# A change to a kernel

A Trainium2 kernel in Tile for eight cores. Each change is traced through the code before it is run; then its result is given, and at the end why.

## The inputs

From the reference program:

~~~python
kernel_name = 'mk_xattn_seq_d2_seqx_r8_a01c1d'
~~~

The reference program's inputs, by name, type and shape, before any split over the cores:

~~~text
x: bfloat16 [2, 512, 128]
ctx_768: bfloat16 [2, 154, 96]
L0_xattn_Wq: bfloat16 [128, 128]
L0_xattn_bq: bfloat16 [128]
L0_xattn_Wk: bfloat16 [96, 128]
L0_xattn_bk: bfloat16 [128]
L0_xattn_Wv: bfloat16 [96, 128]
L0_xattn_bv: bfloat16 [128]
L0_xattn_Wo: bfloat16 [128, 128]
L0_xattn_bo: bfloat16 [128]
L0_xattn_ln_g: bfloat16 [128]
L0_xattn_ln_b: bfloat16 [128]
L0_xattn_W1: bfloat16 [128, 512]
L0_xattn_b1: bfloat16 [512]
L0_xattn_W2: bfloat16 [512, 128]
L0_xattn_b2: bfloat16 [128]
L1_xattn_Wq1: bfloat16 [128, 1024]
L1_xattn_Wk1: bfloat16 [128, 1024]
L1_xattn_Wv1: bfloat16 [128, 1024]
L1_xattn_Wo1: bfloat16 [1024, 128]
L1_xattn_bo1: bfloat16 [128]
L1_xattn_Wq2: bfloat16 [128, 1024]
L1_xattn_Wk2: bfloat16 [96, 1024]
L1_xattn_Wv2: bfloat16 [96, 1024]
L1_xattn_Wo2: bfloat16 [1024, 128]
L1_xattn_bo2: bfloat16 [128]
L1_xattn_Wp: bfloat16 [128, 1024]
L1_xattn_bp: bfloat16 [1024]
L1_xattn_Wf: bfloat16 [512, 128]
L1_xattn_bf: bfloat16 [128]
L1_xattn_g1: bfloat16 [128]
L1_xattn_b1: bfloat16 [128]
L1_xattn_g2: bfloat16 [128]
L1_xattn_b2: bfloat16 [128]
L1_xattn_g3: bfloat16 [128]
L1_xattn_b3: bfloat16 [128]
~~~

## The kernel

This version passes the check below. Parts that the changes do not touch are left out, as marked.

~~~python
import numpy as np
import ml_dtypes
from concourse import mybir
import concourse.bass as bass
AF = mybir.ActivationFunctionType
OP = mybir.AluOpType
BF = mybir.dt.bfloat16
F32 = mybir.dt.float32
P = 128
SAFE_LO, SAFE_HI = 1e-30, 1e30
EXPSET = "natural_log_exp_and_others"
GELUSET = "gelu_and_others"
def input_shard_spec():
    return {
        "x": ("core_a", ("core_b", "hbm"), None),
        "ctx_768": ("core_a", None, None),
        "L1_xattn_Wq1": (None, ("core_a", "core_b", "hbm")),
        "L1_xattn_Wk1": (None, ("core_a", "core_b", "hbm")),
        "L1_xattn_Wq2": (None, ("core_b", "hbm")),
        "L1_xattn_Wk2": (None, ("core_b", "hbm")),
        "L1_xattn_Wv2": (None, ("core_b", "hbm")),
    }
def _consts():
    p = np.arange(P)
    bd = (p[:, None] // 32 == p[None, :] // 32).astype(np.float32)
    h = np.arange(16)
    live = (p[:, None] % 32 < 26)
    m0 = ((p[:, None] // 32 == h[None, :] // 4) & live).astype(np.float32)
    m2 = ((p[:, None] // 32 == h[None, :] % 4) & live).astype(np.float32)
    mj = ((p[:, None] // 8) % 4 == np.arange(4)[None, :]).astype(np.float32)
    hm = (p[:, None] // 8 == h[None, :]).astype(np.float32)
    return np.concatenate([bd, m0, m2, mj, hm], axis=1).astype(ml_dtypes.bfloat16)
def _ind4():
    ind4 = np.zeros((4, 4, P))
    for c in range(4):
        ind4[c, c] = 1
    return ind4.reshape(4, 512).astype(ml_dtypes.bfloat16)
def kernel(tc, ins, outs):
# ... lines 39 to 49 left out
    with (
# ... lines 51 to 55 left out
        tc.psum_pool(name="pm", bufs=2) as pm,
        tc.psum_pool(name="po", bufs=2) as po,
        tc.psum_pool(name="pss", bufs=2) as pss,
    ):
        def after(inst, first):
            tc.add_manual_dep(inst.ins, first.ins.name,
                              mybir.DependencyInfo(mybir.DependencyClass.NoSync, mybir.DependencyReason.DATA),
                              reason="order")
        def wt(name, shape, src, eng):
            t = wp.tile(shape, BF, name=name)
            last[0] = eng.dma_start(out=t[:], in_=src)
            if eng is nc.gpsimd:
                after(last[0], idi)
            return t
        last = [None]
        def row(src, n=1):
            return src[:].rearrange("(a f) -> a f", a=n)
        zero = wp.tile([P, 8], BF, name="zero")
        seen = wp.tile([P, 2, 8], BF, name="seen")
        nc.vector.memset(zero[:], 0.0)
        zf = wp.tile([P, P], BF, name="zf")
        nc.vector.memset(zf[:], 0.0)
        def fill(t, n, prev):
            for _ in range(n):
                if t.dtype == BF:
                    m = nc.tensor.transpose(t, zf[:], zf[:])
                else:
                    m = nc.tensor.matmul(t, lhsT=zf[:], rhs=zf[:], start=True, stop=True)
                if prev is not None:
                    after(m, prev)
            return m
        seent = pm.tile([P, P], F32, tag="m", name="seenp")
        seenp = seent[0:1, 0:1]
        sni = nc.tensor.matmul(seenp, lhsT=zero[:, 0:1], rhs=zero[:, bass.ds(slot0, 1)], start=True, stop=True)
        ident_t = wp.tile([P, P], BF, name="ident")
        nc.vector.memset(ident_t[:], 0.0)
        vlist = [("bq", L0), ("bv", L0), ("ln_g", L0), ("ln_b", L0),
                 ("g1", L1), ("b1", L1), ("g2", L1), ("b2", L1), ("g3", L1), ("b3", L1)]
        vc = wp.tile([P, len(vlist)], BF, name="vc")
        bqd = nc.gpsimd.dma_start(out=vc[:, 0:1], in_=L0("bq")[:].rearrange("(p a) -> p a", a=1))
        idi = nc.gpsimd.affine_select(out=ident_t[:], in_=ident_t[:], compare_op=OP.not_equal, fill=1.0, base=0,
                                      pattern=[[-1, P]], channel_multiplier=1)
        ident = ident_t[:]
        after(idi, bqd)
        mj16 = wp.tile([P, 4, 4], F32, name="mj16")
        nc.vector.memset(mj16[:], 1.0)
        for base, sign in ((0, -1), (7, 1)):
            sel = nc.gpsimd.affine_select(out=mj16[:], in_=mj16[:], compare_op=OP.is_ge, fill=0.0, base=base,
                                          pattern=[[8 * sign, 4], [32 * sign, 4]], channel_multiplier=-sign)
            after(sel, idi)
            idi = sel
        col = {(n, f is L0): i for i, (n, f) in enumerate(vlist)}
        rows = wp.tile([1, 5, P], BF, name="rows")
        rlist = [("bo", L0), ("b2", L0), ("bo1", L1), ("bo2", L1), ("bf", L1)]
        roff = {n: i for i, (n, f) in enumerate(rlist)}
        def vload(n, f, eng):
            i = col[(n, f is L0)]
            last[0] = eng.dma_start(out=vc[:, i:i + 1], in_=f(n)[:].rearrange("(p a) -> p a", a=1))
            if eng is nc.gpsimd:
                after(last[0], idi)
        def rload(n, f, eng):
            last[0] = eng.dma_start(out=rows[:, roff[n], :], in_=row(f(n)))
        sp, act, gp = nc.sync, nc.scalar, nc.gpsimd
        cx = wt("cx", [77, 2, 96], ins["ctx_768"][0].rearrange("(p two) f -> p two f", two=2), sp)
        x0 = wt("x0", [P, P], ins["x"][0], act)
        wk0 = wt("wk0", [96, P], L0("Wk")[:, :], sp)
        wq0 = wt("wq0", [P, P], L0("Wq")[:, :], act)
        cst = wt("cst", [P, 180], ctab[:, :], sp)
        tables = {"last": nc.scalar.preload_act_table_set(EXPSET)}
        after(tables["last"], last[0])
        wv0 = wt("wv0", [96, P], L0("Wv")[:, :], sp)
        wk2 = wt("wk2", [96, 256], L1("Wk2")[:, :], sp)
        wv2 = wt("wv2", [96, 256], L1("Wv2")[:, :], sp)
        vload("ln_b", L0, gp)
        b1r = wt("b1r", [4, P], row(L0("b1"), 4), gp)
        ind4 = wt("ind4", [4, 512], itab[:, :], gp)
        wo0 = wt("wo0", [P, P], L0("Wo")[:, :], gp)
        vload("bv", L0, gp)
        rload("bo", L0, gp)
        after(last[0], idi)
        vload("ln_g", L0, gp)
        gpl = last[0]
        vload("g1", L1, sp)
        wq2 = wt("wq2", [P, 256], L1("Wq2")[:, :], sp)
        wq1 = wt("wq1", [P, P], L1("Wq1")[:, :], sp)
        wk1 = wt("wk1", [P, P], L1("Wk1")[:, :], sp)
        w1 = wt("w1", [P, 512], L0("W1")[:, :], sp)
        rload("b2", L0, sp)
        w2 = wt("w2", [P, 4, P], L0("W2").rearrange("(c p) f -> p c f", p=P), sp)
        vload("b1", L1, sp)
        wv1 = wt("wv1", [P, 1024], L1("Wv1")[:, :], sp)
        wo1 = wt("wo1", [P, 8, P], L1("Wo1").rearrange("(c p) f -> p c f", p=P), sp)
        rload("bo1", L1, sp)
        vload("g2", L1, sp)
        vload("b2", L1, sp)
        wo2 = wt("wo2", [P, 8, P], L1("Wo2").rearrange("(c p) f -> p c f", p=P), sp)
        rload("bo2", L1, sp)
        vload("g3", L1, sp)
        vload("b3", L1, sp)
        wpp = wt("wpp", [P, 1024], L1("Wp")[:, :], sp)
        bpr = wt("bpr", [4, 2, P], L1("bp").rearrange("(a c f) -> c a f", a=2, c=4), sp)
        wf = wt("wf", [P, 4, P], L1("Wf").rearrange("(c p) f -> p c f", p=P), sp)
        rload("bf", L1, sp)
        bd = cst[:, 0:P]
        m0 = cst[:, 128:144]
        m2 = cst[:, 144:160]
        mj = cst[:, 160:164]
        hm = cst[:, 164:180]
        ones = wp.tile([1, P], BF, name="ones")
        onesc = wp.tile([P, 1], BF, name="onesc")
        nc.vector.memset(onesc[:], 1.0)
        nc.vector.memset(ones[:], 1.0)
        eps = wp.tile([P, 1], F32, name="eps")
        nc.vector.memset(eps[:], 1e-5)
        mhalf = wp.tile([P, 1], F32, name="mhalf")
        nc.vector.memset(mhalf[:], -0.5)
        v0m = ap.tile([P, 16, 9], BF, name="v0m")
        v0l = ap.tile([P, 16, 9], BF, name="v0l")
        vo = ap.tile([P, 16, 65], BF, name="vo")
        ctxT = ap.tile([96, 160], BF, name="ctxT")
        KM, KL, VM, VL, XW = 0, 512, 640, 900, 965
        xco = ap.tile([P, XW], BF, name="xco")
        vmo = xco[:, VM:VL].rearrange("p (h d) -> p h d", d=65)
        vlo = xco[:, VL:XW]
        nc.vector.memset(ctxT[:, 154:160], 0.0)
        nc.vector.memset(v0m[:, :, 8:9], 1.0)
        nc.vector.memset(vmo[:, :, 64:65], 1.0)
        nc.vector.memset(vlo[:, 64:65], 1.0)
        nc.vector.memset(vo[:, :, 64:65], 1.0)
        def misc(shape, dt=F32, nm="m"):
            return pm.tile(shape, dt, tag="m", name=nm)
        def rowbias(ps, n, start, stop):
            nc.tensor.matmul(ps, lhsT=ones[:, 0:ps.shape[0]], rhs=rows[:, roff[n], :], start=start, stop=stop)
        def c_(n, l0=False):
            i = col[(n, l0)]
            return vc[:, i:i + 1]
        nc.vector.tensor_copy(seen[:, 0, 0:1], zero[:, bass.ds(slotv, 1)])
        after(nc.gpsimd.tensor_copy(seen[:, 1, 0:1], zero[:, bass.ds(slotp, 1)]), gpl)
        fill(seent[:], 9, sni)
        tcx = misc([96, 2, 80], BF, nm="tcx")
        for i in range(2):
            tci = nc.tensor.transpose(tcx[:, i, 0:77], cx[:, i, :], ident[0:77, 0:77])
        nc.vector.tensor_copy(ctxT[:, 0:154].rearrange("p (a b) -> p a b", a=2), tcx[:, :, 0:77])
        tx = misc([P, P], BF, nm="tx")
        fill(tx[:], 1, tci)
        txi = nc.tensor.transpose(tx[:], x0[:], ident)
        xT = ap.tile([P, P], BF, name="xT")
        xti = nc.vector.tensor_copy(xT[:], tx[:])
        ctxl4 = ap.tile([96, 4, 32], BF, name="ctxl4")
        ctxL = ctxl4[:].rearrange("p a b -> p (a b)")
        kpm = [pss.tile([P, P], F32, tag="s", name="kpm") for _ in range(2)]
        kpl = po.tile([P, P], F32, tag="o", name="kpl")
        qps = po.tile([P, P], F32, tag="o", name="qps")
        fill(kpm[0][:], 1, txi)
        for t in kpm:
            kpi = nc.tensor.matmul(t[:], lhsT=wk0[:], rhs=ctxT[:, 0:128], start=True, stop=True)
        qpi = nc.tensor.matmul(qps[:], lhsT=wq0[:], rhs=xT[:], start=True, stop=True)
        after(qpi, kpi)
        kli = nc.tensor.matmul(kpl[:], lhsT=wk0[:], rhs=ctxT[:, 128:160].unsqueeze(1).broadcast_to([96, 4, 32]),
                               start=True, stop=True)
        after(kli, qpi)
        qpi = kli
        mjf = ap.tile([P, 4], F32, name="mjf")
        after(nc.vector.tensor_reduce(mjf[:], mj16[:], axis=mybir.AxisListType.X, op=OP.add), xti)
        kb = [ap.tile([P, 3, P], BF, name="kb0"), ap.tile([P, 1, P], BF, name="kb1")]
        kbi = nc.vector.tensor_tensor(kb[0][:], kpm[0][:].unsqueeze(1).broadcast_to([P, 3, P]),
                                      mjf[:, 0:3].unsqueeze(2).broadcast_to([P, 3, P]), op=OP.mult)
        nc.scalar.activation(kb[1][:, 0, :], kpm[1][:], AF.Copy, scale=mjf[:, 3:4])
        q0 = ap.tile([P, P], BF, name="q0")
        nc.scalar.activation(q0[:], qps[:], AF.Identity, bias=c_("bq", True))
        k0l = ap.tile([P, P], BF, name="k0l")
        k0l4 = ap.tile([P, 4, P], BF, name="k0l4")
        kli = nc.vector.tensor_tensor(k0l[:], kpl[:], bd, op=OP.mult)
        after(kli, kbi)
        kli = nc.vector.tensor_tensor(k0l4[:], k0l[:].unsqueeze(1).broadcast_to([P, 4, P]),
                                      mj.unsqueeze(2).broadcast_to([P, 4, P]), op=OP.mult)
        sc0 = float(8 ** -0.5)
        el = ap.tile([P, 512], BF, name="el")
        e0 = ap.tile([P, 4, 512], BF, name="e0")
        vps = misc([P, 2, P], nm="vps")
        fi = fill(vps[:, 0, :], 6, qpi)
        def scores0(gq, prev):
            s = pss.tile([P, 2, 4, P], F32, tag="s", name="s")
            for j in range(4):
                for u in range(2):
                    g = gq * 2 + u
                    lhsT = kb[0][32 * g:32 * g + 32, j, :] if j < 3 else kb[1][32 * g:32 * g + 32, 0, :]
                    s0i = nc.tensor.matmul(s[:, u, j, :], lhsT=lhsT, rhs=q0[32 * g:32 * g + 32, :],
                                           start=True, stop=True, tile_position=(32 * g, 0))
                    after(s0i, prev)
            tables["last"] = nc.scalar.activation(e0[:, 2 * gq:2 * gq + 2, :].rearrange("p u f -> p (u f)"),
                                                  s[:].rearrange("p u b f -> p (u b f)"), AF.Exp, scale=sc0)
            return s0i
        s0i = scores0(0, fi)
        sl = po.tile([P, 4, P], F32, tag="o", name="sl")
        s0i = fill(sl[:, 0, :], 3, s0i)
        for j in range(4):
            sli = nc.tensor.matmul(sl[:, j, :], lhsT=k0l4[:, j, :], rhs=q0[:], start=True, stop=True)
            after(sli, s0i)
        nc.scalar.activation(el[:], sl[:].rearrange("p a b -> p (a b)"), AF.Exp, scale=sc0)
        s0i = scores0(1, sli)
        for t, v in ((ctxl4[:], ctxT[:, 128:160].unsqueeze(1).broadcast_to([96, 4, 32])), (v0l[:, :, 8:9], m0.unsqueeze(2))):
            after(nc.vector.tensor_copy(t, v), kli)
        after(nc.tensor.matmul(vps[:, 0, :], lhsT=ctxT[:, 0:128], rhs=wv0[:], start=True, stop=True), sli)
        nc.tensor.matmul(vps[:, 1, :], lhsT=ctxL, rhs=wv0[:], start=True, stop=True)
        nc.vector.tensor_copy(v0m[:, :, 0:8], vps[:, 0, :].rearrange("p (h d) -> p h d", h=16))
        nc.vector.tensor_tensor(v0l[:, :, 0:8], vps[:, 1, :].rearrange("p (h d) -> p h d", h=16),
                                m0.unsqueeze(2).broadcast_to([P, 16, 8]), op=OP.mult)
        k2 = ap.tile([P, 2, 160], BF, name="k2")
        t = misc([P, 2, 160], nm="k2ps")
        for i in range(2):
            k2i = nc.tensor.matmul(t[:, i, :], lhsT=wk2[:, i * P:(i + 1) * P], rhs=ctxT[:], start=True, stop=True)
            after(k2i, s0i)
        nc.vector.tensor_copy(k2[:], t[:])
        t = misc([P, 2, 4, 64], nm="v2ps")
        v2p = [nc.tensor.matmul(t[:, 0], lhsT=ctxT[:, 0:128], rhs=wv2[:], start=True, stop=True),
               nc.tensor.matmul(t[:, 1], lhsT=ctxL, rhs=wv2[:], start=True, stop=True)]
        acts = [nc.scalar.copy(vmo[:, :, 0:64], t[:, 0])]
        for j in range(4):
            js = slice(32 * j, 32 * j + 32)
            acts.append(nc.scalar.copy(vlo[js, 0:64], t[js, 1, j, :]))
        wT = ap.tile([P, 4, P], BF, name="wT")
        def wturn(a, ws, pe=None, dve=None):
            t = misc([P, 2, P], BF, nm="wTp")
            for i, w in enumerate(ws):
                tr = nc.tensor.transpose(t[:, i, :], w, ident)
                if pe is not None:
                    after(tr, pe)
            ev = (nc.vector.tensor_copy if dve is not None else nc.scalar.copy)(wT[:, a:a + 2, :], t[:])
            if dve is None:
                acts.append(ev)
            if dve is not None:
                after(ev, dve)
            return tr
        wk1g = wp.tile([P, P], BF, name="wk1g")
        wki = nc.gpsimd.tensor_scalar(wk1g[:], wk1[:], scalar1=c_("g1"), scalar2=None, op0=OP.mult)
        after(wki, gpl)
        w1g = wp.tile([P, 512], BF, name="w1g")
        nc.gpsimd.tensor_scalar(w1g[:], w1[:], scalar1=c_("ln_g", True), scalar2=None, op0=OP.mult)
        wt2 = wturn(2, (wq2[:, 0:P], wq2[:, P:2 * P]))
        for a in acts:
            after(a, tables["last"])
            tables["last"] = a
        identf = wp.tile([P, P], F32, name="identf")
        after(nc.vector.tensor_copy(identf[:], ident), kli)
        o0 = po.tile([P, 16, 9], F32, tag="o", name="o0")
        fill(o0[:].rearrange("p a b -> p (a b)")[:, 0:P], 7, k2i)
        terms = [(e0, h, h) for h in range(8)] + [(el, j, slice(j, 16, 4)) for j in range(4)] + [(e0, h, h) for h in range(8, 16)]
        o0i = None
        for n, (t, k, h) in enumerate(terms):
            prev = o0i
            lhsT = el[:, k * P:(k + 1) * P] if t is el else e0[:, k // 4, (k % 4) * P:(k % 4 + 1) * P]
            o0i = nc.tensor.matmul(o0[:, h, :], lhsT=lhsT, rhs=(v0l if t is el else v0m)[:, h, :],
                                   start=(n == 0), stop=(n == len(terms) - 1), skip_group_check=True)
            if prev is not None:
                after(o0i, prev)
            if n == 11:
                after(v2p[0], o0i)
                after(v2p[1], v2p[0])
                after(wt2, v2p[1])
                o0i = wt2
        rall = ap.tile([P, 48, 1], F32, name="rall")
        r0 = rall[:, 0:16]
        nc.vector.reciprocal(r0, o0[:, :, 8:9])
        a0 = ap.tile([P, P], BF, name="a0")
        nc.vector.tensor_tensor(a0[:].rearrange("p (h d) -> p h d", h=16), o0[:, :, 0:8],
                                r0.broadcast_to([P, 16, 8]), op=OP.mult)
        hpst = [pss.tile([P, 8, P], F32, tag="s", name="hps") for _ in range(2)]
        hbi = o0i
        for hps, ks in zip(hpst, ((0, 1), (1, 4))):
            hb = [nc.tensor.matmul(hps[:, 0:ks[1] - ks[0], :], lhsT=b1r[:], rhs=ind4[:, P * ks[0]:P * ks[1]], start=True, stop=False,
                                   skip_group_check=True)]
            for k in range(*ks):
                hb.append(nc.tensor.matmul(hps[:, k - ks[0], :], lhsT=w1[:, k * P:(k + 1) * P], rhs=c_("ln_b", True).broadcast_to([P, P]),
                                           start=False, stop=False, skip_group_check=True))
            for m in hb[:2] if ks[0] == 0 else hb[:1]:
                after(m, hbi)
                hbi = m
        ta = misc([P, P], BF, nm="ta")
        tai = nc.tensor.transpose(ta[:], a0[:], ident)
        after(tai, hbi)
        aT = ap.tile([P, P], BF, name="aT")
        ati = nc.vector.tensor_scalar(aT[:], ta[:], scalar1=c_("bv", True), scalar2=None, op0=OP.add)
        ops = po.tile([P, P], F32, tag="o", name="ops")
        rbi = nc.tensor.matmul(ops[:], lhsT=ones[:], rhs=rows[:, roff["bo"], :], start=True, stop=False)
        after(rbi, tai)
        opi = nc.tensor.matmul(ops[:], lhsT=aT[:], rhs=wo0[:], start=False, stop=True)
        wturn(0, (wq1[:], wk1g[:]), tai, ati)
        dve_last, zti = [None], [None]
        hti, mvi, hni, tpi = [None], [None], [None], [None]
        def layernorm_T(src, gname, bname, l0, tag, then_gelu, keep=None, mid=None, tp=None, z=None, hold=None, root=None):
            st = dp.tile([P, 6], F32, name="st", tag="st")
            mv = dp.tile([P, 2], F32, name="mv", tag="mv")
            nc.vector.bn_stats(st[:], src)
            mvi[0] = nc.vector.bn_aggr(mv[:], st[:])
            lv = dp.tile([P, 1], F32, name="lv", tag="lv")
            rs = dp.tile([P, 1], F32, name="rs", tag="rs")
            if root is not None:
                dve_last[0] = nc.vector.tensor_scalar(lv[:], mv[:, 1:2], scalar1=1e-5, scalar2=None, op0=OP.add)
                root.tensor_tensor(rs[:], lv[:], mhalf[:], op=OP.pow)
            else:
                ln = nc.scalar.activation(lv[:], mv[:, 1:2], AF.Ln, bias=eps[:])
                ex = nc.scalar.activation(rs[:], lv[:], AF.Exp, scale=-0.5)
            if tables and root is None:
                after(ln, tables["last"])
                tables["last"] = ex
                if then_gelu:
                    tables["last"] = nc.scalar.preload_act_table_set(GELUSET)
                    after(tables["last"], ex)
            if keep is not None:
                kpi_ = nc.vector.tensor_copy(keep, src)
                after(kpi_, mvi[0] if root is None else dve_last[0])
                src = keep
                dve_last[0] = kpi_
            if mid is not None:
                mid()
            hn = dp.tile([P, P], BF, name="hn", tag="hn")
            if hold is not None:
                hold = dve_last[0]
            hni[0] = nc.vector.tensor_scalar(hn[:], src, scalar1=mv[:, 0:1], scalar2=rs[:], op0=OP.subtract, op1=OP.mult)
            if hold is not None:
                after(hni[0], hold)
            if tp is None:
                tp = misc([P, P], BF, nm="tp")
            tpi[0] = nc.tensor.transpose(tp[:], hn[:], ident)
            if z is not None:
                zti[0] = nc.vector.tensor_copy(z, tp[:])
                if gname is None:
                    hti[0] = zti[0]
                    return None
            hT = ap.tile([P, P], BF, name="hT" + tag)
            hti[0] = nc.vector.tensor_scalar(hT[:], tp[:], scalar1=c_(gname, l0), scalar2=c_(bname, l0),
                                             op0=OP.mult, op1=OP.add)
            return hT
        fps = po.tile([P, P], F32, tag="o", name="fps")
        xo = ap.tile([P, P], F32, name="xo")
        fpi = [None]
        def residual0():
            after(nc.vector.tensor_tensor(xo[:], ops[:], x0[:], op=OP.add), mvi[0])
            after(nc.tensor.matmul(fps[:], lhsT=ones[:], rhs=rows[:, roff["b2"], :], start=True, stop=False), mps_last[0])
            fpi[0] = nc.tensor.matmul(fps[:], lhsT=identf[:], rhs=xo[:], start=False, stop=False)
        mps, mps_last = [], [None]
        for u in range(2):
            t = misc([P, P], nm="mps")
            mpi = nc.tensor.matmul(t[:], lhsT=wT[64 * u:64 * u + 64, 0, :], rhs=wT[64 * u:64 * u + 64, 1, :],
                                   start=True, stop=True, tile_position=(64 * u, 0))
# ... lines 402 to 404 left out
        for m in hb[1:]:
            after(m, mpi)
            mpi = m
        fill(hpst[0][:, 4, :], 6, mpi)
        zT0 = ap.tile([P, P], BF, name="zT0")
        layernorm_T(ops[:], None, None, True, "0", True, None, residual0, None, zT0[:])
        mo = ap.tile([P, 2 * P], BF, name="mo")
        for u in range(2):
            after(nc.vector.tensor_copy(mo[:, u * P:(u + 1) * P], mps[u][:]), mvi[0])
        mall = ap.tile([P, 8, 2 * P], BF, name="mall")
# ... lines 415 to 418 left out
        tp1 = misc([P, P], BF, nm="tp")
        fill(tp1[:], 4, tpi[0])
        hg = ap.tile([P, 4, P], BF, name="hg")
        for k in range(4):
            hmm = nc.tensor.matmul(hpst[k > 0][:, k - (k > 0), :], lhsT=w1g[:, k * P:(k + 1) * P], rhs=zT0[:], start=False,
                                   stop=(k in (0, 3)), skip_group_check=True)
        for a, b in ((0, 1), (1, 3), (3, 4)):
            gl = nc.scalar.activation(hg[:, a:b, :], hpst[a > 0][:, a - (a > 0):b - (a > 0), :], AF.Gelu)
            after(gl, tables["last"])
            tables["last"] = gl
        tables["last"] = nc.scalar.preload_act_table_set(EXPSET)
        after(tables["last"], gl)
        fill(tp1[:], 5, hmm)
        for c in range(4):
            f4 = nc.tensor.matmul(fps[:], lhsT=hg[:, c, :], rhs=w2[:, c, :], start=False, stop=(c == 3))
        x1 = ap.tile([P, P], F32, name="x1")
        fill(tp1[:], 18, f4)
        zT = ap.tile([P, P], BF, name="zT")
        xnT = layernorm_T(fps[:], "g1", "b1", False, "1", False, x1[:], None, tp1, zT[:], root=nc.gpsimd)
        gT = ap.tile([P, 16, P], BF, name="gT")
        gmm = [None]
        def dchain(inst):
            if dve_last[0] is not None:
                after(inst, dve_last[0])
            dve_last[0] = inst
        def gproj(g):
            t = pm.tile([P, 4, P], F32, tag="m", name="gps") if g % 2 == 0 else po.tile([P, 4, P], F32, tag="o", name="gps")
            if g == 0:
                fill(t[:, 0, :], 5, tpi[0])
            for i in range(4):
                h = 4 * g + i
                gmm[0] = nc.tensor.matmul(t[:, i, :], lhsT=mall[:, h // 2, (h % 2) * P:(h % 2 + 1) * P], rhs=xnT[:],
                                          start=True, stop=True)
                after(gmm[0], smm[0])
            dchain(nc.vector.tensor_copy(gT[:, 4 * g:4 * g + 4, :], t[:]))
        def vproj(b):
            t = pm.tile([P, 8, 64], F32, tag="m", name="vp") if b == 0 else po.tile([P, 8, 64], F32, tag="o", name="vp")
            vpi = nc.tensor.matmul(t[:], lhsT=xnT[:], rhs=wv1[:, 512 * b:512 * b + 512], start=True, stop=True)
            after(vpi, gmm[0])
            smm[0] = vpi
            if b == 0:
                nc.scalar.copy(vo[:, 0:8, 0:64], t[:])
            else:
                dchain(nc.vector.tensor_copy(vo[:, 8:16, 0:64], t[:]))
        smm = [tpi[0]]
# ... lines 464 to 468 left out
        wpg = wp.tile([P, 1024], BF, name="wpg")
        dchain(nc.vector.tensor_scalar(wpg[:], wpp[:], scalar1=c_("g3"), scalar2=None, op0=OP.mult))
        xall = ap.tile([P, 8, P], BF, name="xall")
        va = [ap.tile([P, 8, 260], BF, name="va%d" % g) for g in range(4)]
        xka = ap.tile([P, 8, VM], BF, name="xka")
        xva = ap.tile([P, 8, XW - VM], BF, name="xva")
        own = [vo[:, 4 * g:4 * g + 4, :].rearrange("p a d -> p (a d)") for g in range(4)]
        xg = ap.tile([P, 8, P], BF, name="xg")
        cg = ap.tile([96, 8, 160], BF, name="cg")
        moves = [(xall, zT[:])] + list(zip(va, own)) + [(xka, xco[:, 0:VM]), (xva, xco[:, VM:XW]), (xg, x0[:]), (cg, ctxT[:])]
        vx = [ap.tile([P, 4, 260], BF, name="vx%d" % g) for g in range(4)]
        def take(g):
            dchain(nc.vector.tensor_copy(vx[g][:], va[g][:, bass.ds(slotv, 4), :]))
        cct = tc.collective(replica_groups=groups, shared_outs=[m[0][:] for m in moves], sems=len(moves) - 1)
        cc = cct.__enter__()
        def send(k):
            cc.remote_dma_broadcast_einops(moves[k][0][:], moves[k][1], remote_sem=cc.sems[min(k, 7)], repeat="R p f -> S p R f")
        def recv_(k):
            cc.wait_inc(cc.sems[k], 16, acquire=[moves[k][0][:]])
# ... lines 488 to 492 left out
        def xslot(c):
            return xall[:, bass.ds(slot0 + c, 1), :].rearrange("p a f -> p (a f)")
        on = ap.tile([P, 16, 64], BF, name="on")
        oT = ap.tile([P, 8, P], BF, name="oT")
        def vslot(c, g, i):
            return vx[g][:, c, 65 * i:65 * i + 65]
        pe_last = [None]
        def chain(inst):
            if pe_last[0] is not None:
                after(inst, pe_last[0])
            pe_last[0] = inst
        def achain(inst):
            after(inst, tables["last"])
            tables["last"] = inst
        def norm(ops_, g, base, on, late=None):
            r = rall[:, base + 4 * g:base + 4 * g + 4]
            dchain(nc.vector.reciprocal(r, ops_[:, :, 64:65]))
            if late is not None:
                late.append((ops_, r, g))
                return
            dchain(nc.vector.tensor_tensor(on[:, 4 * g:4 * g + 4, :], ops_[:, :, 0:64], r.broadcast_to([P, 4, 64]), op=OP.mult))
        def turn(g, on, oT, tag="m", n=0):
            t = {"m": pm, "s": pss, "o": po}[tag].tile([P, 2, P], BF, tag=tag, name="oTp") if isinstance(tag, str) else tag
            if n:
                pe_last[0] = fill(t[:, 0, :], n, pe_last[0])
            for i in range(2):
                chain(nc.tensor.transpose(t[:, i, :], on[:, 4 * g + 2 * i:4 * g + 2 * i + 2, :].rearrange("p a d -> p (a d)"), ident))
            return oT[:, 2 * g:2 * g + 2, :], t[:]
        def evac(d, s, eng):
            if eng == "d":
                dchain(nc.vector.tensor_copy(d, s))
            else:
                achain(nc.scalar.copy(d, s))
        def proj(g, oT, wo, y):
            for i in range(2):
                k = 2 * g + i
                chain(nc.tensor.matmul(y, lhsT=oT[:, k, :], rhs=wo[:, k, :], start=False, stop=(k == 7)))
# ... lines 530 to 532 left out
        def scores(k):
            n = len(groups_[k])
            s = pss.tile([P, 2, 512], F32, tag="s", name="s")
            if k == 0:
                fill(s[:, 0, 0:P], 2, smm[0])
            for u, (g, c) in enumerate(groups_[k]):
                smm[0] = nc.tensor.matmul(s[:, u, :], lhsT=xslot(c), rhs=gT[:, 4 * g:4 * g + 4, :].rearrange("p a b -> p (a b)"),
                                          start=True, stop=True)
                if pe_last[0] is not None:
                    chain(smm[0])
            e = ep.tile([P, 2, 512], BF, tag="e", name="e")
            tables["last"] = nc.scalar.activation(e[:, 0:n, :], s[:, 0:n, :], AF.Exp, scale=0.125)
            for u, cell in enumerate(groups_[k]):
                es[cell] = e[:, u, :]
        scores(0)
# ... lines 548 to 555 left out
        for u in range(2):
            t = pm.tile([P, 2, 160], F32, tag="m", name="kk") if u else po.tile([P, 2, 160], F32, tag="o", name="kk")
# ... lines 558 to 562 left out
            for lo, hi, n in ((KM, KL, P), (KL, VM, 32)):
                off = 0 if n == P else P
                dst = xco[:, lo:hi].rearrange("p (i u s) -> p u i s", i=2, u=2)[:, u]
                dchain(nc.vector.tensor_copy(dst, t[:, :, off:off + n]))
        send(5)
        recv_(3)
# ... lines 569 to 575 left out
        v2m = ap.tile([P, 4, 260], BF, name="v2m")
        kxm = [ap.tile([P, 512], BF, name="kxm%d" % c) for c in range(4)]
        kxl = ap.tile([P, 4, P], BF, name="kxl")
        v2l = [ap.tile([P, 2, 260], BF, name="v2l%d" % c) for c in range(2)]
        def kcopy(c, base, eng):
            return eng.tensor_copy(kxm[c][:], xka[:, bass.ds(base + c, 1), KM:KL].rearrange("p a f -> p (a f)"))
        for c in (2, 3):
            kcopy(c, slotp, nc.gpsimd)
        for c in range(2):
            v2i = nc.gpsimd.tensor_tensor(v2l[c][:].rearrange("p c (j d) -> p c j d", d=65),
                                          xva[:, bass.ds(slotp + 2 * c, 2), VL - VM:XW - VM].unsqueeze(2).broadcast_to([P, 2, 4, 65]),
                                          m2[:, 0:4].unsqueeze(1).unsqueeze(3).broadcast_to([P, 2, 4, 65]), op=OP.mult)
        okall = ap.tile([P, 8], F32, name="okall")
        after(nc.gpsimd.memset(okall[:], 0.0), v2i)
        y1 = None
        ogs = {}
        def norm_late():
            for o_, r_, g in late:
                dchain(nc.vector.tensor_tensor(on[:, 4 * g:4 * g + 4, :], o_[:, :, 0:64], r_.broadcast_to([P, 4, 64]), op=OP.mult))
        late = []
        def attend(*qs, **kw):
            for q in qs:
                g, c = cells[q]
                if c == 0:
                    ogs[g] = (pss if g == 3 else po).tile([P, 4, 65], F32, tag="s" if g == 3 else "o", name="og")
                og = ogs[g]
                for i in range(4):
                    chain(nc.tensor.matmul(og[:, i, :], lhsT=es[cells[q]][:, i * P:(i + 1) * P], rhs=vslot(c, g, i),
                                           start=(c == 0 and i == 0), stop=(c == 3 and i == 3), skip_group_check=True))
                if c == 3:
                    norm(og, g, 16, on, late if kw else None)
        scores(4)
        attend(0, 1, 2)
# ... lines 609 to 639 left out
        x2 = ap.tile([P, P], F32, name="x2")
        y2 = misc([P, P], nm="y2")
        sl2 = po.tile([P, 4, P], F32, tag="o", name="sl2")
        fill(sl2[:, 0, :], 10, pe_last[0])
        def residual2():
            chain(nc.tensor.matmul(y2[:], lhsT=ones[:], rhs=rows[:, roff["bo2"], :], start=True, stop=False))
            chain(nc.tensor.matmul(y2[:], lhsT=identf[:], rhs=x2[:], start=False, stop=False))
            fill(sl2[:, 0, :], 5, pe_last[0])
            dchain(nc.vector.tensor_copy(kxl[:], xka[:, bass.ds(slotv, 4), KL:VM]))
            dchain(kcopy(0, slotv, nc.vector))
# ... lines 650 to 655 left out
        on2 = ap.tile([P, 16, 64], BF, name="on2")
        oT2 = ap.tile([P, 8, P], BF, name="oT2")
        el2 = ap.tile([P, 3, P], BF, name="el2")
        e2 = []
        fill(sl2[:, 0, :], 5, tpi[0])
        for g in range(3):
            nc.tensor.matmul(sl2[:, g, :], lhsT=kxl[:, g, :], rhs=x2T[:], start=True, stop=True)
        tables["last"] = nc.scalar.activation(el2[:], sl2[:, 0:3, :], AF.Exp, scale=0.125)
        s = pss.tile([P, 8, P], F32, tag="s", name="s2")
        pe_last[0] = nc.tensor.matmul(s[:, 3, :], lhsT=kxl[:, 3, :], rhs=x2T[:], start=True, stop=True)
        for i in range(4):
            chain(nc.tensor.matmul(s[:, 4 + i, :], lhsT=kxm[0][:, i * P:i * P + P], rhs=x2T[:], start=True, stop=True))
        e = ep.tile([P, 5, P], BF, tag="e", name="e2")
        tables["last"] = nc.scalar.activation(e[:], s[:, 3:8, :], AF.Exp, scale=0.125)
        e2.append(e[:, 1:5, :])
        els = [el2[:, 0, :], el2[:, 1, :], el2[:, 2, :], e[:, 0, :]]
        def cross_scores(g):
            s = (pss, pss, po, pm)[g].tile([P, 4, P], F32, tag="ssom"[g], name="s2")
            for i in range(4):
                mm = nc.tensor.matmul(s[:, i, :], lhsT=kxm[g][:, i * P:i * P + P], rhs=x2T[:], start=True, stop=True)
                chain(mm)
            e = ep.tile([P, 4, P], BF, tag="e", name="e2")
            tables["last"] = nc.scalar.activation(e[:], s[:], AF.Exp, scale=0.125)
            e2.append(e[:])
        late.clear()
        def cross_unit(g, t=None):
            og = (pss, po)[g % 2].tile([P, 4, 65], F32, tag="so"[g % 2], name="og2")
            chain(nc.tensor.matmul(og[:], lhsT=els[g], rhs=v2l[g // 2][:, g % 2, :].rearrange("p (h d) -> p h d", d=65),
                                   start=True, stop=False, skip_group_check=True))
            if t is not None:
                pe_last[0] = fill(t, 2, pe_last[0])
            for i in range(4):
                chain(nc.tensor.matmul(og[:, i, :], lhsT=e2[g][:, i, :], rhs=v2m[:, g, 65 * i:65 * i + 65],
                                       start=False, stop=(i == 3), skip_group_check=True))
            norm(og, g, 32, on2, late if g > 1 else None)
        cross_scores(1)
        cross_scores(2)
# ... lines 693 to 697 left out
        def gbias(t, base, lo, hi):
            hst.append((t, base, lo, hi))
            chain(nc.tensor.matmul(t, lhsT=bpr[:, base // 4, :], rhs=ind4[:, P * lo:P * hi], start=True, stop=False))
            for c in range(lo, hi):
                k = base + c
                chain(nc.tensor.matmul(t[:, c - lo, :], lhsT=wpp[:, k * P:(k + 1) * P], rhs=c_("b3").broadcast_to([P, P]),
                                       start=False, stop=False))
        hgt = [pss.tile([P, 8, P], F32, tag="s", name="hgt")]
        cross_unit(3, hgt[0][:, 4, :])
        for o_, r_, g in late:
            dchain(nc.vector.tensor_tensor(on2[:, 4 * g:4 * g + 4, :], o_[:, :, 0:64], r_.broadcast_to([P, 4, 64]), op=OP.mult))
        evac(*turn(0, on2, oT2), "a")
        evac(*turn(1, on2, oT2, "o"), "a")
        gbias(hgt[0][:, 0:1, :], 4, 0, 1)
        pe_last[0] = fill(hgt[0][:, 4, :], 2, pe_last[0])
        evac(*turn(2, on2, oT2), "a")
        proj(0, oT2, wo2, y2[:])
        evac(*turn(3, on2, oT2, "s"), "d")
        proj(1, oT2, wo2, y2[:])
        pe_last[0] = fill(hgt[0][:, 4, :], 2, pe_last[0])
        proj(2, oT2, wo2, y2[:])
        proj(3, oT2, wo2, y2[:])
        x3 = ap.tile([P, P], F32, name="x3")
        hgt.append(pss.tile([P, 8, P], F32, tag="s", name="hgt"))
        hat = [po.tile([P, 4, P], F32, tag="o", name="hat") for _ in range(2)]
# ... lines 723 to 725 left out
        zT3 = ap.tile([P, P], BF, name="zT3")
        layernorm_T(y2[:], None, None, False, "3", True, x3[:], None, None, zT3[:])
        ok = ap.tile([P, 48], F32, name="ok")
        ok2 = ap.tile([P, 48], F32, name="ok2")
        okp = ap.tile([P, 1], F32, name="okp")
        rf = rall[:].rearrange("p a b -> p (a b)")
        nc.gpsimd.tensor_scalar(ok[:], rf, scalar1=SAFE_LO, scalar2=None, op0=OP.is_ge)
        nc.gpsimd.tensor_scalar(ok2[:], rf, scalar1=SAFE_HI, scalar2=None, op0=OP.is_le)
        nc.gpsimd.tensor_tensor(ok2[:], ok2[:], ok[:], op=OP.mult)
        okr = nc.vector.tensor_reduce(okp[:], ok2[:], axis=mybir.AxisListType.X, op=OP.min)
        after(okr, mvi[0])
        with tc.collective(replica_groups=groups, shared_outs=[okall[:]], sems=1) as cc:
            (recv,) = cc.sems
            cc.remote_dma_broadcast_einops(okall[:].unsqueeze(2), okp[:], remote_sem=recv, repeat="R p f -> S p R f")
            cc.wait_inc(recv, 16, acquire=[okall[:]])
        gg = ap.tile([P, 4, P], BF, name="gg")
        ag = ap.tile([P, 4, P], BF, name="ag")
        okb = ap.tile([P, 8], BF, name="okb")
# ... lines 744 to 748 left out
        x3h = ap.tile([P, 2, P], BF, name="x3h")
# ... lines 750 to 765 left out
        oki = ap.tile([1, 8], mybir.dt.int32, name="oki")
        okm = ap.tile([1, 1], mybir.dt.int32, name="okm")
# ... lines 768 to 770 left out
        for a, b, gt in ((0, 1, hst[0][0]), (1, 3, hst[1][0]), (3, 4, hst[3][0])):
            gl = nc.scalar.activation(gg[:, a:b, :], gt, AF.Gelu)
            after(gl, tables["last"])
            tables["last"] = gl
            agi = nc.vector.tensor_tensor(ag[:, a:b, :], hat[0][:, a:b, :], gg[:, a:b, :], op=OP.mult)
            for e in range(2):
                for c in range(a, b):
# ... lines 778 to 780 left out
        xf = ap.tile([64, 2 * P], BF, name="xf")
        nc.scalar.copy(xf[:, 0:P], y3[0][:])
        nc.scalar.copy(xf[:, P:2 * P], y3[1][:])
        every = ap.tile([64, 8, 2 * P], BF, name="every")
# ... lines 785 to 793 left out
        def fallback():
            ds = bass.ds
            X = mybir.AxisListType.X
            def ft(shape, name, dt=BF):
                return fp.tile(shape, dt, tag=name, name=name)
            def transposed(src, name, rows_=P, cols=P):
                t = misc([cols, rows_], BF, nm="ftp")
                nc.tensor.transpose(t[:], src, ident)
                o = ft([cols, rows_], name)
                nc.vector.tensor_copy(o[:], t[:])
                return o
            def mm_sb(lhsT, rhs, m, n, name):
                t = misc([m, n], nm="fmm")
                nc.tensor.matmul(t[:], lhsT=lhsT, rhs=rhs, start=True, stop=True)
                o = ft([m, n], name)
                nc.vector.tensor_copy(o[:], t[:])
                return o
            def attend(qT, kT, scale, dst, vals, d):
# ... lines 812 to 818 left out
                nc.vector.tensor_reduce(mx[:], s[:], axis=X, op=OP.max)
                nc.vector.tensor_scalar(nm[:], mx[:], scalar1=-scale, scalar2=None, op0=OP.mult)
                p = ft([P, n], "fp%d" % n)
                nc.scalar.activation(p[:], s[:], AF.Exp, bias=nm[:], scale=scale, accum_out=sm[:])
                nc.vector.reciprocal(rc[:], sm[:])
                parts = [transposed(p[:, a:min(a + P, n)], "fpT%d" % (a + n), cols=min(P, n - a)) for a in range(0, n, P)]
                o = po.tile([P, d], F32, tag="o", name="fo")
                for i, (pt, v) in enumerate(zip(parts, vals)):
                    nc.tensor.matmul(o[:], lhsT=pt[:], rhs=v, start=(i == 0), stop=(i == len(vals) - 1))
                nc.vector.tensor_scalar(dst, o[:], scalar1=rc[:], scalar2=None, op0=OP.mult)
            def out_proj(onat, w, bias, res, name):
                y = po.tile([P, P], F32, tag="o", name="fy")
                rowbias(y[:], bias, True, False)
                for k in range(8):
                    oT_ = transposed(onat[:, k * P:(k + 1) * P], "foT")
                    nc.tensor.matmul(y[:], lhsT=oT_[:], rhs=w[:, k, :], start=False, stop=(k == 7))
                o = ft([P, P], name, F32)
                nc.vector.tensor_tensor(o[:], y[:], res, op=OP.add)
                return o
            tables.clear()
            x1g = ap.tile([P, 8, P], F32, name="x1g")
            xng = ap.tile([P, 8, P], BF, name="xng")
            zng = ap.tile([P, 8, P], BF, name="zng")
            fout = ap.tile([P, 8, P], BF, name="fout")
            with tc.For_i(0, 8, 1) as i:
# ... lines 844 to 851 left out
                nc.vector.tensor_scalar(qT[:], t[:], scalar1=c_("bq", True), scalar2=None, op0=OP.add)
                kT = mm_sb(wk0[:], cT[:, 0:154], P, 154, "fkT")
                vM = mm_sb(cT[:, 0:128], wv0[:], P, P, "fvM")
                vL = mm_sb(cT[:, 128:154], wv0[:], 26, P, "fvL")
                an = ft([P, P], "fan")
                with tc.For_i(0, 16, 1) as h:
                    qm = ft([P, P], "fqm")
                    nc.vector.tensor_tensor(qm[:], qT[:], hm[:, ds(h, 1)].broadcast_to([P, P]), op=OP.mult)
                    oh = ft([P, 8], "foh")
                    vh = ft([P, 8], "fvh")
# ... lines 862 to 870 left out
                ops_ = po.tile([P, P], F32, tag="o", name="fops")
# ... lines 872 to 876 left out
                hp = pss.tile([P, 4, P], F32, tag="s", name="fhp")
# ... lines 878 to 882 left out
                f_ = po.tile([P, P], F32, tag="o", name="ff")
# ... lines 884 to 894 left out
            with tc.For_i(0, 8, 4) as b0:
# ... lines 896 to 899 left out
                with tc.For_i(0, 4, 1) as j:
# ... lines 901 to 936 left out
                    for base in (4, 0):
                        t = pss.tile([P, 4, P], F32, tag="s", name="fhp")
# ... lines 939 to 945 left out
                    ag_ = ft([P, 4, P], "fag")
                    nc.vector.tensor_tensor(ag_[:], hh[1][:], gg_[:], op=OP.mult)
                    y = po.tile([P, P], F32, tag="o", name="fy3")
                    rowbias(y[:], "bf", True, False)
# ... lines 950 to 958 left out
~~~

## The check

Each version is built for the chip and then run in the instruction-level simulator with its race detector on. The run must end, and the outputs must be finite and agree with the reference within bounds. A version can fail by a data race, a semaphore race, a deadlock, NaN or inf, wrong values, a read of memory that it has not written, or a refusal by the build. The simulator fills memory that was never written with NaN and refuses most reads of bytes that still belong to an earlier tile. Tile gives a tile its slot at its first write; tiles of one tag take their slots in the order in which the code first writes them, while other ready work may be reordered; a deadlock over slots is found when the kernel is built.

## Change 1, to the kernel above

~~~diff
--- before.py
+++ after.py
@@ -203,26 +203,30 @@
         xti = nc.vector.tensor_copy(xT[:], tx[:])
         ctxl4 = ap.tile([96, 4, 32], BF, name="ctxl4")
         ctxL = ctxl4[:].rearrange("p a b -> p (a b)")
-        kpm = [pss.tile([P, P], F32, tag="s", name="kpm") for _ in range(2)]
+        qps = pss.tile([P, P], F32, tag="s", name="qps")
         kpl = po.tile([P, P], F32, tag="o", name="kpl")
-        qps = po.tile([P, P], F32, tag="o", name="qps")
+        kpm = [po.tile([P, P], F32, tag="o", name="kpm"), pss.tile([P, P], F32, tag="s", name="kpm")]
         fill(kpm[0][:], 1, txi)
-        for t in kpm:
-            kpi = nc.tensor.matmul(t[:], lhsT=wk0[:], rhs=ctxT[:, 0:128], start=True, stop=True)
+        kpi = nc.tensor.matmul(kpm[0][:], lhsT=wk0[:], rhs=ctxT[:, 0:128], start=True, stop=True)
         qpi = nc.tensor.matmul(qps[:], lhsT=wq0[:], rhs=xT[:], start=True, stop=True)
         after(qpi, kpi)
+        kpi = nc.tensor.matmul(kpm[1][:], lhsT=wk0[:], rhs=ctxT[:, 0:128], start=True, stop=True)
+        after(kpi, qpi)
+        qpi = kpi
         kli = nc.tensor.matmul(kpl[:], lhsT=wk0[:], rhs=ctxT[:, 128:160].unsqueeze(1).broadcast_to([96, 4, 32]),
                                start=True, stop=True)
         after(kli, qpi)
         qpi = kli
         mjf = ap.tile([P, 4], F32, name="mjf")
         after(nc.vector.tensor_reduce(mjf[:], mj16[:], axis=mybir.AxisListType.X, op=OP.add), xti)
-        kb = [ap.tile([P, 3, P], BF, name="kb0"), ap.tile([P, 1, P], BF, name="kb1")]
-        kbi = nc.vector.tensor_tensor(kb[0][:], kpm[0][:].unsqueeze(1).broadcast_to([P, 3, P]),
-                                      mjf[:, 0:3].unsqueeze(2).broadcast_to([P, 3, P]), op=OP.mult)
-        nc.scalar.activation(kb[1][:, 0, :], kpm[1][:], AF.Copy, scale=mjf[:, 3:4])
         q0 = ap.tile([P, P], BF, name="q0")
         nc.scalar.activation(q0[:], qps[:], AF.Identity, bias=c_("bq", True))
+        kb = [ap.tile([P, n, P], BF, name="kb") for n in (2, 1, 1)]
+        kbi = nc.vector.tensor_tensor(kb[0][:], kpm[0][:].unsqueeze(1).broadcast_to([P, 2, P]),
+                                      mjf[:, 0:2].unsqueeze(2).broadcast_to([P, 2, P]), op=OP.mult)
+        prev, kbi = kbi, nc.vector.tensor_scalar(kb[1][:, 0, :], kpm[0][:], scalar1=mjf[:, 2:3], scalar2=None, op0=OP.mult)
+        after(kbi, prev)
+        nc.scalar.activation(kb[2][:, 0, :], kpm[1][:], AF.Copy, scale=mjf[:, 3:4])
         k0l = ap.tile([P, P], BF, name="k0l")
         k0l4 = ap.tile([P, 4, P], BF, name="k0l4")
         kli = nc.vector.tensor_tensor(k0l[:], kpl[:], bd, op=OP.mult)
@@ -233,27 +237,31 @@
         el = ap.tile([P, 512], BF, name="el")
         e0 = ap.tile([P, 4, 512], BF, name="e0")
         vps = misc([P, 2, P], nm="vps")
-        fi = fill(vps[:, 0, :], 6, qpi)
-        def scores0(gq, prev):
+        fi = fill(vps[:, 0, :], 3, qpi)
+        def scores0(gq, js, prev):
             s = pss.tile([P, 2, 4, P], F32, tag="s", name="s")
-            for j in range(4):
+            for i, j in enumerate(js):
                 for u in range(2):
                     g = gq * 2 + u
-                    lhsT = kb[0][32 * g:32 * g + 32, j, :] if j < 3 else kb[1][32 * g:32 * g + 32, 0, :]
-                    s0i = nc.tensor.matmul(s[:, u, j, :], lhsT=lhsT, rhs=q0[32 * g:32 * g + 32, :],
+                    lhsT = kb[max(j - 1, 0)][32 * g:32 * g + 32, j if j < 2 else 0, :]
+                    s0i = nc.tensor.matmul(s[:, u, i, :], lhsT=lhsT, rhs=q0[32 * g:32 * g + 32, :],
                                            start=True, stop=True, tile_position=(32 * g, 0))
                     after(s0i, prev)
-            tables["last"] = nc.scalar.activation(e0[:, 2 * gq:2 * gq + 2, :].rearrange("p u f -> p (u f)"),
-                                                  s[:].rearrange("p u b f -> p (u b f)"), AF.Exp, scale=sc0)
+            n = len(js)
+            exp0(e0[:, 2 * gq:2 * gq + 2, P * js[0]:P * (js[0] + n)], s[:, :, 0:n, :].rearrange("p u b f -> p u (b f)"))
             return s0i
-        s0i = scores0(0, fi)
+        def exp0(dst, src):
+            ei = nc.scalar.activation(dst, src, AF.Exp, scale=sc0)
+            after(ei, tables["last"])
+            tables["last"] = ei
+        s0i = scores0(0, (2, 3), scores0(0, (0, 1), fi))
         sl = po.tile([P, 4, P], F32, tag="o", name="sl")
-        s0i = fill(sl[:, 0, :], 3, s0i)
+        s0i = fill(sl[:, 0, :], 5, s0i)
         for j in range(4):
             sli = nc.tensor.matmul(sl[:, j, :], lhsT=k0l4[:, j, :], rhs=q0[:], start=True, stop=True)
             after(sli, s0i)
-        nc.scalar.activation(el[:], sl[:].rearrange("p a b -> p (a b)"), AF.Exp, scale=sc0)
-        s0i = scores0(1, sli)
+        exp0(el[:], sl[:].rearrange("p a b -> p (a b)"))
+        s0i = scores0(1, range(4), sli)
         for t, v in ((ctxl4[:], ctxT[:, 128:160].unsqueeze(1).broadcast_to([96, 4, 32])), (v0l[:, :, 8:9], m0.unsqueeze(2))):
             after(nc.vector.tensor_copy(t, v), kli)
         after(nc.tensor.matmul(vps[:, 0, :], lhsT=ctxT[:, 0:128], rhs=wv0[:], start=True, stop=True), sli)
~~~

### Trace

1. The diff, hunk by hunk.
 - Hunk 1a: `qps` moves from `po` to `pss` tag "s"; `kpm[0]` moves to `po` tag "o"; `kpm[1]` stays in `pss`. The matmul order becomes `kpm[0]`, `qps`, `kpm[1]`, `kpl`.
 - Hunk 1b: `kb` becomes three `ap` tiles of shapes [P,2,P], [P,1,P], [P,1,P] made by `ap.tile([P, n, P], BF, name="kb") for n in (2, 1, 1)`. VectorE writes `kb[0]` and `kb[1]`, ScalarE writes `kb[2]`. The `q0` activation is moved up.
 - Hunk 2: `vps` fill goes from 6 to 3; `scores0` takes a list `js` and indexes `kb[max(j - 1, 0)]`; group 0 runs as two `s` tiles; `exp0` chains every Exp on `tables["last"]`; `sl` fill goes from 3 to 5.

2. PSUM space. Tag "s" is at most [P,2,4,P] F32 = 4096 B, two banks, with two slots: 4 banks. Tag "m" at most 2048 B, two slots: 2 banks. Tag "o" likewise: 2 banks. The sum is 8 of 8, and no moved tile exceeds 512 B, so it closes.

3. First writes in `pss`: `qps`, `kpm[1]`, `s`(0,(0,1)), `s`(0,(2,3)), `s`(1). Does any of them wait on its own consumer? `s`(0,(0,1)) takes the slot of `qps`, released when `q0` is written. `s`(0,(2,3)) takes the slot of `kpm[1]`, released when `kb[2]` is written from it. `s`(1) takes the slot of `s`(0,(0,1)), released by its `exp0`. Within this tag nothing looks backward, as long as the `kb` writes can run.

4. First writes in `po`: `kpm[0]` by `fill(kpm[0][:], 1, txi)`, then `kpl`, then `sl`. `kpm[0]` is released after the writes of `kb[0]` and `kb[1]`; `kpl` after `k0l`. `sl` can take whichever frees. This again depends on the `kb` writes running.

5. Indices. For j=0: `kb[0]`, column 0. j=1: `kb[0]`, column 1. j=2: `kb[1]`, column 0. j=3: `kb[2]`, column 0. The masks are `mjf[:, 0:2]`, `mjf[:, 2:3]`, `mjf[:, 3:4]`, so values match j. For `js=(2,3)` the destination is `e0[:, 0:2, 256:512]` and the source is `s[:, :, 0:2, :]`, both [P,2,256]. For `range(4)`, `js[0]`=0 and `len(js)`=4, giving [P,2,512]. Values and shapes close.

6. Operands. `tensor_scalar` on VectorE takes one PSUM tensor plus an SBUF [P,1] scalar and writes bf16 to SBUF; the PSUM rule in the Trainium skill limits VectorE to one PSUM tensor input, which holds. The Copy activation with a [P,1] scale is the earlier form. `exp0` is defined before the first call of `scores0`, so the closure finds it.

7. Are the three `kb` tiles three buffers? They carry no `tag`, and all have the same `name="kb"`. Tiles of one tag share `bufs` slots, and here a tile without a tag takes one from its name. The printed code shows which name counts: `wt` creates every weight through one variable, `t = wp.tile(shape, BF, name=name)`, and those weights live together, so there the given `name` separates them. Other groups of live tiles in `ap` are given distinct names: `"va%d" % g`, `"vx%d" % g`, `"kxm%d" % c`, `"v2l%d" % c`; the old code had "kb0" and "kb1". The new three therefore share the tag "kb".

8. How many slots does tag "kb" have? The `ap` pool line lies in the left-out lines 51 to 55. It can be bounded by space, since `bufs` multiplies each tag. Bytes per partition of some printed `ap` tiles: `va` 16640, `xka` 10240, `vx` 8320, `xva` 5200, `cg` 2560, `xall` 2048, `xg` 2048: 47056. Add `e0`, `mall`, `gT`, `kxm`, `every`, `x1g` at 4096 each: 71632. Add `vo` 2080, `xco` 1930, `v2m` 2080, `v2l` 2080: 79802. Add `on`, `oT`, `on2`, `oT2`, `xng`, `zng`, `fout` at 2048 each: 94138. Three slots each would be 282414 B, against about 208 KiB = 212992 B usable per the Trainium skill's SBUF page. So `ap` has at most two slots per tag.

9. Does sharing close into a cycle with one slot? Run it by hand. `kb[0]` is written first, on VectorE, and holds the slot. `kb[1]` is next: its `tensor_scalar` cannot get the slot until every reader of `kb[0]` is done. The readers are the j=0,1 matmuls of group 0 and also those of group 1, since `scores0(1, range(4), sli)` reads `kb[0][64:96]` and `kb[0][96:128]`.
 - Group 1 matmuls carry `after(s0i, prev)` with prev = `sli`.
 - `sli` carries `after(sli, s0i)`, where `s0i` is the last of `fill(sl[:, 0, :], 5, s0i)`, itself ordered after the last matmul of `scores0(0, (2, 3), ...)`.
 - That last matmul is j=3, u=1, reading `kb[2]`, which queues behind `kb[1]` for the same slot. The j=2 matmuls read `kb[1]` itself.
 So `kb[1]` or `kb[2]` waits for group 1, and group 1 waits for a matmul that reads `kb[2]`. The cycle is closed.

10. With two slots: `kb[0]` and `kb[1]` both fit. `kb[2]`, the third first write, needs either `kb[0]` or `kb[1]` released. `kb[0]` is read by group 1 at j=0,1 and `kb[1]` by group 1 at j=2. Both last reads are ordered after `sli`, hence after the j=3 matmul of group 0, which needs `kb[2]`. The cycle closes here too. With one slot there is a further edge: `after(kli, kbi)` holds `k0l` behind the write of `kb[1]`, so `k0l4` and `sl` also stall.

11. Could reordering free it? The tile dependency (release after all accessors) and the `after` edges are both fixed; the readers of `kb[0]` in group 1 cannot move before `sli`. No schedule escapes.

12. Remaining places. `exp0` chains `el` after the second Exp of group 0 and group 1 after `el`; the producers run in the same order, so that chain adds no second cycle. The reduced `vps` fill writes zeros that later `start=True` matmuls overwrite; harmless. `q0` moved up still reads `qps` and `vc`, written before.

13. Weighing. Indices, PSUM space and operand rules hold. The one fault is the shared name "kb": three tiles needed at once with at most two slots, on every schedule. A deadlock over slots is found at build, before any value is computed. The residual doubt is whether a repeated name without a tag really shares slots; the distinct names elsewhere in `ap` speak for it. Forecast: deadlock.

Verdict before the run: it deadlocks (chance of passing: 6 in 100).

### Result

The version deadlocked.

~~~text
concourse.bass_interp.DeadlockException: Deadlock detected!
Tile kb_255 (needed by I-258, InstTensorScalarPtr from kernel.py::227) is waiting for a slot of tag 'kb' (without tag= or offset=, a tile's tag is its name) of pool 'a' (bufs=1); all of that tag's slots are held by kb_254.
If the tiles on a line above must be live at the same time, raise bufs= for their tag or give some of them another tag.
Core 0, ins I-259, InstActivation from kernel.py::229 deadlocked waiting for instruction I-258, InstTensorScalarPtr from kernel.py::227 to start in instruction I-259
Core 0, ins I-262, InstTensorTensor from kernel.py::232 deadlocked waiting for instruction I-258, InstTensorScalarPtr from kernel.py::227 to start in instruction I-262
Core 0, ins I-263, InstTensorTensor from kernel.py::234 deadlocked waiting for instruction I-262, InstTensorTensor from kernel.py::232 to complete in instruction I-263
Core 0, ins I-277, InstMatmult from kernel.py::247 deadlocked waiting for instruction I-258, InstTensorScalarPtr from kernel.py::227 to complete in instruction I-277
Core 0, ins I-278, InstMatmult from kernel.py::247 deadlocked waiting for instruction I-258, InstTensorScalarPtr from kernel.py::227 to complete in instruction I-278
Core 0, ins I-278, InstMatmult from kernel.py::247 deadlocked waiting for instruction I-277, InstMatmult from kernel.py::247 to start in instruction I-278
Core 0, ins I-279, InstMatmult from kernel.py::247 deadlocked waiting for instruction I-259, InstActivation from kernel.py::229 to complete in instruction I-279
Core 0, ins I-279, InstMatmult from kernel.py::247 deadlocked waiting for instruction I-278, InstMatmult from kernel.py::247 to start in instruction I-279
Core 0, ins I-280, InstMatmult from kernel.py::247 deadlocked waiting for instruction I-25
~~~

## Trying a fix

Steps 7 and 9 found this fault. The message confirms the one-slot case: pool 'a' has bufs=1, kb_254 holds the only slot of tag 'kb', and kb_255, needed by I-258, the `tensor_scalar` that writes `kb[1]`, waits for it. The three tiles need separate names, as "kb0" and "kb1" had before.

~~~diff
--- before.py
+++ after.py
@@ -222,5 +222,5 @@
         q0 = ap.tile([P, P], BF, name="q0")
         nc.scalar.activation(q0[:], qps[:], AF.Identity, bias=c_("bq", True))
-        kb = [ap.tile([P, n, P], BF, name="kb") for n in (2, 1, 1)]
+        kb = [ap.tile([P, n, P], BF, name="kb%d" % i) for i, n in enumerate((2, 1, 1))]
         kbi = nc.vector.tensor_tensor(kb[0][:], kpm[0][:].unsqueeze(1).broadcast_to([P, 2, P]),
                                       mjf[:, 0:2].unsqueeze(2).broadcast_to([P, 2, P]), op=OP.mult)
~~~

Names "kb0", "kb1" and "kb2" give each tile its own tag and slot, so no `kb` write waits for a reader in group 1. The three hold 512, 256 and 256 bytes per partition, the same 1024 as the old pair, so space holds. The PSUM slots and the indices close in steps 2 to 6. The remaining risk is an ordering cycle or a race that the deadlock hid, above all in the new `exp0` chain. Chance of passing: 88 in 100.

The patched version passed the check.

The run confirms that one tag per `kb` tile closes the deadlock, and that neither the new `exp0` chain nor the moved PSUM tiles hid a second fault that the check reports; the patched version was not run on a chip. The patch cures the fault and adds no order. It gives up no part of the change and takes the same 1024 bytes as the old pair. A different `tag=` for each tile would serve as well, and the message also offers more `bufs=` for the tag.

## Why change 1 failed

A tile without `tag=` or `offset=` takes its name as tag, and tiles of one tag share that tag's `bufs` slots. The message states the naming rule for this pool. A slot passes on only after the last reader of the tile in it, so tiles that must be live together need as many slots or different tags. Before the change, the distinct names "kb0" and "kb1" gave each tile its own slot.

On a chip. The build stops while the instructions are being ordered, so no program exists and nothing reaches a chip.

The trace in hindsight. The forecast was right, for the real cause. Step 7 found the shared tag and step 9 decided it with the one-slot cycle; the message settles the doubt left in step 13 and gives the slot count. Step 8 bounded that left-out number by space: its sums 47056, 71632, 79802 and 94138 recount, and three slots would need 282414 bytes against about 208 KiB. The two-slot cycle of step 10 follows from the printed edges but was not run. Step 7 inferred that a name serves as tag from `wt` and the distinct names in `ap`; the message confirms it, and the patched version passed with nothing but the names changed.

To carry over. When a change makes several tiles under one tag, or under one name and no tag, count how many must be live at once against the slots of that tag, following each tile's last reader through the data dependencies and the `after` edges back to the later tiles' first writes.
